# A change to a kernel

A Trainium2 kernel in raw Bass. Each change is traced through the code before it is run; then its result is given, and at the end why.

## The inputs

From the reference program:

~~~python
kernel_name = 'mk_xattn_ffn_d1_seqx_r4_a8d2b6'
~~~

The reference program's inputs, by name, type and shape:

~~~text
x: float32 [16, 256, 256]
ctx_1024: float32 [16, 77, 256]
L0_xattn_w_q: float32 [256, 256]
L0_xattn_b_q: float32 [256]
L0_xattn_w_k: float32 [256, 256]
L0_xattn_b_k: float32 [256]
L0_xattn_w_v: float32 [256, 256]
L0_xattn_b_v: float32 [256]
L0_xattn_w_o: float32 [256, 256]
L0_xattn_b_o: float32 [256]
L0_ffn_router_w: float32 [256, 8]
L0_ffn_gate_w: float32 [8, 256, 1024]
L0_ffn_up_w: float32 [8, 256, 1024]
L0_ffn_down_w: float32 [8, 1024, 256]
~~~

## The kernel

This version passes the check below. Parts that the changes do not touch are left out, as marked.

~~~python
from contextlib import ExitStack
import numpy as np
import concourse.bass as bass
from concourse import mybir
from concourse.alu_op_type import AluOpType as ALU
F32 = mybir.dt.float32
F16 = mybir.dt.float16
I32 = mybir.dt.int32
U32 = mybir.dt.uint32
ACT = mybir.ActivationFunctionType
AX = mybir.AxisListType
P = 128
B, S, D = 16, 256, 256
KS = 77
H, DK = 16, 16
E, F = 8, 1024
T = B * S
KC = D // P
NT = S // P
FC = F // P
HG = 4
UNITS = NT * H // HG
VW = DK + 1
EPS = 1e-5
WS = 32.0
# ... lines 26 to 40 stand in the diff
ROUTE = 3
STAGES = 6
SCATTER = 2 * NT * 16
class At:
# ... lines 45 to 50 left out
    def value(self, per, k=0):
        n = per * self.plus + k
        return n if self.reg is None else self.reg * (per * self.times) + n
def after(eng, sem, value):
    if not isinstance(value, int) or value > 0:
        eng.wait_ge(sem, value)
def apart(eng, passed):
    eng.sem_inc(passed, 1)
def build(nc, x, ctx_t, w_q, b_q, w_k, b_k, w_v, b_v, w_o, b_o, router_w, gate_w, up_w, down_w, out):
    rows_dram = nc.dram_tensor("expert_rows", (E * REGION, RW), F32, kind="Internal").ap()
    x_tiles = x.rearrange("(b t p) d -> b p t d", t=NT, p=P)
    out_tiles = out[0:T, :].rearrange("(b t p) d -> b p t d", t=NT, p=P)
    with ExitStack() as stack:
        def sb(name, shape, dt=F32):
            return stack.enter_context(nc.sbuf_tensor(name, shape, dt))
        def bank(name):
            return stack.enter_context(nc.psum_tensor(name, [P, 512], F32))
        def sem(name):
            return stack.enter_context(nc.semaphore(name))
        ident = sb("ident", [P, P])
        ident16 = sb("ident16", [P, P], F16)
        before = sb("before", [P, P], F16)
        ones16 = sb("ones16", [P, P], F16)
        minus16 = sb("minus16", [P, P], F16)
        head_mask = sb("head_mask", [P, P // DK], F16)
        expert_i = sb("expert_i", [P, E], I32)
# ... lines 77 to 83 stand in the diff
        r_stage = sb("r_stage", [P, KC, E])
        r_hi = sb("r_hi", [P, KC, E], F16)
        r_lo = sb("r_lo", [P, KC, E], F16)
# ... lines 87 to 90 left out
        bv = sb("bv", [KS, D])
        bv32 = sb("bv32", [KS, D])
        bo = sb("bo", [P, D])
        xin = sb("xin", [P, NT, D])
        xn = sb("xn", [P, NT, D])
# ... lines 96 to 125 left out
        rows = sb("rows", [P, 2, NT, RW])
        expl = sb("expl", [P, NT, E])
        top = sb("top", [P, NT, E])
        top_at = sb("top_at", [P, NT, E], U32)
        pick = sb("pick", [P, NT, 2, E])
        both16 = sb("both16", [P, NT, E], F16)
# ... lines 132 to 136 left out
        slot_of = sb("slot_of", [P, NT, 2, E])
        slot_f = sb("slot_f", [P, NT, 2])
        slot_u = sb("slot_u", [P, 2, NT, 2], U32)
# ... lines 140 to 168 stand in the diff
        ps_att, ps_a, ps_r, ps_c = banks[4:8]
        ps_logits = ps_r[:, 0:NT * E].rearrange("p (t e) -> p t e", t=NT)
        ps_ranks = [ps_r[:, (NT + n) * E:(NT + n + 1) * E] for n in range(NT + 1)]
        ps_rank_pair = ps_r[:, NT * E:2 * NT * E].rearrange("p (t e) -> p t e", t=NT)
# ... lines 173 to 180 stand in the diff
        e_in = sem("e_in")
        w_hi_ready = sem("w_hi_ready")
        w_lo_ready = sem("w_lo_ready")
        bias_ready = sem("bias_ready")
        const_base = sem("const_base")
        const_ready = sem("const_ready")
# ... lines 187 to 243 left out
        counted = sem("counted")
        tables_ready = sem("tables_ready")
        pad_out = sem("pad_out")
# ... lines 247 to 254 stand in the diff
        h_hi_ready = sem("h_hi_ready")
        h_lo_ready = sem("h_lo_ready")
        y_made = sem("y_made")
        meta_ready = sem("meta_ready")
        y_ready = sem("y_ready")
        added = sem("added")
        e_hi_ready = sem("e_hi_ready")
        e_lo_ready = sem("e_lo_ready")
        block = stack.enter_context(nc.Block())
        def load_expert(eng, e):
            for m, w in enumerate((gate_w, up_w)):
                eng.dma_start(e_stage[:, m * KC * F:(m + 1) * KC * F].rearrange("p (c f) -> p c f", c=KC),
                              w[bass.ds(e, 1), :, :].rearrange("a (c p) f -> p (a c) f", p=P)).then_inc(e_in, 16)
            eng.dma_start(e_stage[:, 2 * KC * F:].rearrange("p (c d) -> p c d", c=FC),
                          down_w[bass.ds(e, 1), :, :].rearrange("a (c p) d -> p (a c) d", p=P)).then_inc(e_in, 16)
        def batches(eng, body):
# ... lines 271 to 275 left out
            for first in range(B, B + STAGES - 1):
                body(*[At(first - stage) if first - stage < B else None for stage in range(STAGES)])
        def early_pieces(c, r):
            return range(EARLY) if r and not c else ()
        def unit(c, b, a, u):
            at, v = (c, u + UNITS) if u < 0 else (b, u) if u < UNITS else (a, u - UNITS)
            return (at, v) if at else None
        def low_done(eng, i, u):
            back, v = divmod(u, UNITS)
            on_act = v in LOW_ON_ACT
            done = [w for w in range(v + 1) if (w in LOW_ON_ACT) == on_act]
            per = len(LOW_ON_ACT) if on_act else UNITS - len(LOW_ON_ACT)
# ... lines 288 to 301 stand in the diff
                sp.dma_start(w_stage[:, n, :, :], w.rearrange("(c p) e -> p c e", p=P)).then_inc(w_in, 16)
            sp.dma_start(xin[:], x_tiles[0]).then_inc(x_in, 16)
            sp.dma_start(cx[:], ctx_t[0].rearrange("(c p) k -> p c k", p=P)).then_inc(cx_in, 16)
# ... lines 305 to 310 left out
            load_expert(sp, 0)
            def load_a(j):
                after(sp, xn_ready, j.value(NT))
                sp.dma_start(xin[:], x_tiles[bass.ds(j.value(1), 1)].rearrange("a p t d -> p (a t) d")).then_inc(x_in, 16)
                after(sp, cx_lo_ready, j.value(1))
                sp.dma_start(cx[:], ctx_t[bass.ds(j.value(1), 1)].rearrange("a (c p) k -> p (a c) k", p=P)).then_inc(cx_in, 16)
            def store_c(j):
                after(sp, x2_ready, j.value(1, 1))
                sp.dma_start(out_tiles[bass.ds(j.value(1), 1)].rearrange("a p t d -> p (a t) d"), x2[:]).then_inc(x2_out, 16)
            def load_c(j):
                after(sp, x2_ready, j.value(1))
                sp.dma_start(xres[:], x_tiles[bass.ds(j.value(1), 1)].rearrange("a p t d -> p (a t) d")).then_inc(xres_in, 16)
            load_a(At(1))
            load_a(At(2))
            with sp.Fori(0, B - 3) as k:
                load_a(At(3, k, 1))
                store_c(At(0, k, 1))
                load_c(At(1, k, 1))
            for j in range(B - 3, B):
                store_c(At(j))
# ... lines 331 to 369 stand in the diff
            def three(dst, a_hi, a_lo, b_hi, b_lo, chunks):
                for c in range(chunks):
                    pe.matmul(dst, a_hi(c), b_hi(c), start=c == 0, stop=False)
                    pe.matmul(dst, a_hi(c), b_lo(c), start=False, stop=False)
                    mm = pe.matmul(dst, a_lo(c), b_hi(c), start=False, stop=c == chunks - 1)
                return mm
            def turn_x(j):
                after(pe, xn_ready, j.value(NT, NT))
                after(pe, kv_full, j.value(KC + 1, KC + 1))
                for t in range(NT):
                    for c in range(KC):
                        mm = pe.transpose(ps_a[:, c * S + t * P:c * S + (t + 1) * P], xn[:, t, c * P:(c + 1) * P], ident[:])
                mm.then_inc(xt_turned, 1)
# ... lines 383 to 391 left out
            def project_q(j):
                after(pe, xt_lo_ready, j.value(1, 1))
                for m in range(KC):
                    mm = three(ps_a[:, m * S:(m + 1) * S],
                               lambda c: w_hi[:, 0, c, m * P:(m + 1) * P], lambda c: w_lo[:, 0, c, m * P:(m + 1) * P],
                               lambda c: xt_hi[:, c, :], lambda c: xt_lo[:, c, :], KC)
                mm.then_inc(q_made, 1)
            def score(i, par, u):
                t, v = divmod(u, UNITS // NT)
                m, half = divmod(v, 2)
# ... lines 402 to 409 left out
            def turn_probs(i, u):
                after(pe, exp_ready, i.value(UNITS, u + 1))
                low_done(pe, i, u - 2)
                for h in range(HG):
                    mm = pe.matmul(ps_probs[u % 2][0:KS, h * P:(h + 1) * P], probs[:, u % 2, h, :], ident[:], is_transpose=True,
# ... lines 415 to 420 left out
            def weigh_values(i, par, u):
# ... lines 422 to 427 left out
                for g in range(HG):
                    h = v * HG + g
                    mm = three(ps_att[:, h * VW:(h + 1) * VW],
# ... lines 431 to 433 left out
            def turn_att(j):
                after(pe, att_ready, j.value(NT, NT))
                after(pe, x2_ready, j.value(1))
                for t in range(NT):
                    for c in range(KC):
                        mm = pe.transpose(ps_c[:, c * S + t * P:c * S + (t + 1) * P], att[:, t, c * P:(c + 1) * P], ident[:])
                mm.then_inc(at_turned, 1)
            def project_o(j):
                after(pe, at_lo_ready, j.value(1, 1))
                for t in range(NT):
                    mm = three(ps_c[:, t * D:(t + 1) * D],
# ... lines 445 to 447 left out
            def turn_x2(r, par):
                after(pe, row_ready, r.value(2, 2))
                after(pe, slots_ready, r.value(1))
                parts = rows[:, par, :, 0:D].bitcast(F16)
                for c in range(KC):
                    for l in range(2):
                        for t in range(NT):
                            mm = pe.transpose(ps_x2t[:, c, l, t * P:(t + 1) * P],
                                              parts[:, t, l * D + c * P:l * D + (c + 1) * P], ident16[:])
                mm.then_inc(x2_turned, 1)
            def router(r):
                after(pe, x2t_ready, r.value(1, 1))
                for t in range(NT):
                    mm = three(ps_logits[:, t, :],
                               lambda c: x2t[:, c, 0, t * P:(t + 1) * P], lambda c: x2t[:, c, 1, t * P:(t + 1) * P],
                               lambda c: r_hi[:, c, :], lambda c: r_lo[:, c, :], KC)
                mm.then_inc(logits_made, 1)
# ... lines 465 to 471 left out
            pe.wait_ge(const_ready, 10)
            pe.wait_ge(w_lo_ready, 5)
            def body(n, a, b, c, r, z):
                extra = {0: [(z, ranks)],
                         1: [(a, turn_x), (c, turn_att)],
                         2: [(a, project_q)],
                         3: [(c, project_o)],
                         4: [(r, lambda r: turn_x2(r, r.plus % 2))],
                         5: [(r, router)],
                         7: [(n, project_kv)]}
                for u in range(UNITS):
                    if at := unit(c, b, a, u + 2):
                        score(at[0], at[0].plus % 2, at[1])
                    if (at := unit(c, b, a, u - 1)) and at[1] in LOW_ON_ACT:
                        take_high(*at)
                    if at := unit(c, b, a, u - 2):
                        weigh_values(at[0], at[0].plus % 2, at[1])
                    if b:
                        turn_probs(b, u)
                    for at, stage in extra.get(u, []):
                        if at:
                            stage(at)
# ... lines 494 to 559 stand in the diff
                act.wait_ge(w_in, 64)
                act.activation(w_hi[:, n, :, :], w_stage[:, n, :, :], ACT.Copy, scale=WS).then_inc(w_hi_ready, 1)
            act.wait_ge(r_in, 80)
            act.activation(r_hi[:], r_stage[:], ACT.Copy, scale=WS).then_inc(w_hi_ready, 1)
            act.wait_ge(bias_ready, 3)
            def split_x(j):
                after(act, xt_turned, j.value(1, 1))
                after(act, q_made, j.value(1))
                act.activation(xt_hi[:].rearrange("p c s -> p (c s)"), ps_a[:], ACT.Copy).then_inc(xt_hi_ready, 1)
# ... lines 569 to 574 left out
            def exponentials(i, u):
                after(act, shifted, i.value(UNITS, u + 1))
                act.activation(probs[:, u % 2, :, :], probs[:, u % 2, :, :], ACT.Exp, scale=S_SCALE).then_inc(exp_ready, 1)
            def split_probs(i, u):
                after(act, p_turned, i.value(UNITS, u + 1))
                after(act, pv_made, i.value(UNITS, u - 1))
                act.activation(pt_hi[:, u % 2, :], ps_probs[u % 2][0:KS, :], ACT.Copy).then_inc(pt_hi_ready, 1)
            def split_att(j):
                after(act, at_turned, j.value(1, 1))
                after(act, o_made, j.value(1))
                act.activation(at_hi[:].rearrange("p c s -> p (c s)"), ps_c[:], ACT.Copy).then_inc(at_hi_ready, 1)
            def copy_x2(r):
                after(act, x2_turned, r.value(1, 1))
                act.activation(x2t[:].rearrange("p c l s -> p (c l s)"), ps_x2t[:].rearrange("p c l s -> p (c l s)"),
                               ACT.Copy).then_inc(x2t_ready, 1)
            def split_weights(e, parity, n):
                cols = slice(n * PIECE, (n + 1) * PIECE)
                act.activation(e_hi[:, parity, cols], e_stage[:, cols], ACT.Copy, scale=WS).then_inc(e_hi_ready, 1)
            def split_early(pieces):
                act.wait_ge(e_in, 48)
                for n in pieces:
                    split_weights(0, 0, n)
            def router_exp(r):
                after(act, shift_ready, r.value(1, 1))
                act.activation(expl[:], expl[:], ACT.Exp, scale=1.0 / WS).then_inc(expl_ready, 1)
            def low_probs(i, u):
                after(act, p_rest, i.value(len(LOW_ON_ACT), of_act(u)))
                act.activation(pt_lo[:, u % 2, :], ps_probs[u % 2][0:KS, :], ACT.Copy).then_inc(lo_by_act, 1)
            def norm(j, which, src, dst, used, per, ready, m):
                after(act, ln, m.value(LN_STEPS, LN_STEPS))
                after(act, used, j.value(per))
                for t in range(NT):
                    at = which * NT + t
                    act.activation(dst[:, t, :], src[:, t, :], ACT.Identity, bias=ln_bias[:, at:at + 1],
                                   scale=ln_rstd[:, at:at + 1]).then_inc(ready, 1)
            def body(n, a, b, c, r, z):
                m = a or (r and r + 3)
                early = early_pieces(c, r)
                extra = {0: [(a, lambda j: norm(j, 0, xin, xn, xt_turned, 1, xn_ready, m))],
                         1: [(a, split_x), (c, split_att)],
                         2: [(r, lambda j: norm(j, 1, x2, x2n, row_ready, 2, x2n_ready, m))],
                         3: [(a, lambda j: split_q(j, j.plus % 2))],
                         4: [(early, split_early), (r, copy_x2)],
                         7: [(r, router_exp)]}
                for u in range(UNITS):
                    if (at := unit(c, b, a, u - 1)) and at[1] in LOW_ON_ACT:
                        low_probs(*at)
                    if at := unit(c, b, a, u + 1):
                        exponentials(*at)
                    if b:
                        split_probs(b, u)
                    for at, stage in extra.get(u, []):
                        if at:
# ... lines 628 to 659 stand in the diff
                return ap.unsqueeze(2)
            for n in range(4):
                dve.wait_ge(w_hi_ready, n + 1)
                dve.scalar_tensor_tensor(w_lo[:, n, :, :].rearrange("p c e -> p (c e)"),
                                         w_stage[:, n, :, :].rearrange("p c e -> p (c e)"), WS,
                                         w_hi[:, n, :, :].rearrange("p c e -> p (c e)"), ALU.mult, ALU.subtract).then_inc(w_lo_ready, 1)
            dve.wait_ge(w_hi_ready, 5)
            dve.scalar_tensor_tensor(r_lo[:], r_stage[:], WS, r_hi[:], ALU.mult, ALU.subtract).then_inc(w_lo_ready, 1)
            dve.wait_ge(r_in, 80)
            for full, scaled in ((bq, bq32), (bk, bk32), (bv, bv32)):
                dve.tensor_scalar(scaled[:], full[:], WS, None, ALU.mult).then_inc(bias_ready, 1)
            dve.memset(ln_mv[:], 0.0).then_inc(bias_ready, 1)
            dve.wait_ge(const_ready, 10)
# ... lines 673 to 680 left out
            def statistics(m, n, c):
# ... lines 682 to 684 left out
                def step(ins):
                    nonlocal done
                    ins.then_inc(ln, 1)
                    done += 1
# ... lines 689 to 781 left out
            def route_top(r):
                done = 0
                def step(ins):
                    nonlocal done
                    ins.then_inc(route, 1)
                    done += 1
# ... lines 788 to 808 left out
            def combine_weights(r, par):
                after(dve, expl_ready, r.value(1, 1))
                done = 0
                def step(ins):
                    nonlocal done
                    ins.then_inc(route_w, 1)
                    done += 1
# ... lines 816 to 827 left out
            def take_slots(r, par):
                after(dve, ranks_made, r.value(1, 1))
                done = 0
                def step(ins):
                    nonlocal done
                    ins.then_inc(route_s, 1)
                    done += 1
# ... lines 835 to 849 left out
            def low_weights(e, parity, n):
                cols = slice(n * PIECE, (n + 1) * PIECE)
                dve.wait_ge(e_hi_ready, e * PIECES + (n + 1))
                dve.scalar_tensor_tensor(e_lo[:, parity, cols], e_stage[:, cols], WS, e_hi[:, parity, cols],
                                         ALU.mult, ALU.subtract).then_inc(e_lo_ready, 1)
# ... lines 855 to 857 left out
            def body(n, a, b, c, r, z):
# ... lines 859 to 863 left out
                def finish(chain):
                    for _ in chain:
                        pass
# ... lines 867 to 885 left out
                for u in range(UNITS):
# ... lines 887 to 903 left out
                    for at, stage in outer.get(u, []):
                        if at:
                            stage(at)
                            between()
                while under_way:
                    under_way = [chain for chain in under_way if next(chain, False) is None]
            batches(dve, body)
            dve.wait_ge(slots_ready, B)
            done = 0
            def step(ins):
                nonlocal done
                ins.then_inc(counted, 1)
                done += 1
# ... lines 917 to 985 stand in the diff
            pool.memset(ident16[:], 0.0).then_inc(const_base, 1)
            pool.memset(minus16[:], 0.0).then_inc(const_base, 1)
            pool.memset(before[:], 1.0).then_inc(const_base, 1)
            pool.memset(head_mask[:], 1.0).then_inc(const_base, 1)
            pool.memset(pads[:], 0.0).then_inc(const_base, 1)
            pool.wait_ge(const_base, 6)
            pool.affine_select(out=ident[:], in_=ident[:], compare_op=ALU.not_equal, fill=1.0, base=0,
                               pattern=[[-1, P]], channel_multiplier=1).then_inc(const_ready, 1)
            pool.affine_select(out=ident16[:], in_=ident16[:], compare_op=ALU.not_equal, fill=1.0, base=0,
                               pattern=[[-1, P]], channel_multiplier=1).then_inc(const_ready, 1)
            pool.affine_select(out=minus16[:], in_=minus16[:], compare_op=ALU.not_equal, fill=-1.0, base=0,
                               pattern=[[-1, P]], channel_multiplier=1).then_inc(const_ready, 1)
            pool.affine_select(out=before[:], in_=before[:], compare_op=ALU.is_ge, fill=0.0, base=-1,
                               pattern=[[1, P]], channel_multiplier=-1).then_inc(const_ready, 1)
            pool.affine_select(out=head_mask[:], in_=head_mask[:], compare_op=ALU.is_ge, fill=0.0, base=0,
                               pattern=[[-DK, P // DK]], channel_multiplier=1).then_inc(const_base, 1)
            pool.wait_ge(const_base, 7)
            pool.affine_select(out=head_mask[:], in_=head_mask[:], compare_op=ALU.is_ge, fill=0.0, base=DK - 1,
                               pattern=[[DK, P // DK]], channel_multiplier=-1).then_inc(const_ready, 1)
            pool.memset(ones16[:], 1.0).then_inc(const_ready, 1)
# ... lines 1006 to 1018 stand in the diff
                apart(pool, passed)
                pool.tensor_copy(cx_hi[:], cx[:]).then_inc(cx_hi_ready, 1)
                after(pool, cx_hi_ready, j.value(1, 1))
                pool.tensor_tensor(cx_lo[:], cx[:], cx_hi[:], ALU.subtract).then_inc(cx_lo_ready, 1)
            def split_kv(j, par):
                after(pool, kv_full, j.value(KC + 1, KC + 1))
                after(pool, kd_ready, j.value(1))
                apart(pool, passed)
# ... lines 1027 to 1029 left out
                apart(pool, passed)
                pool.tensor_copy(v_parts[:, par, 0, :, 0:DK], v_heads).then_inc(v_part, 1)
                after(pool, k_part, j.value(2, 1))
                pool.tensor_tensor(k_parts[:, 1, :, :], k_full[:], k_parts[:, 0, :, :], ALU.subtract).then_inc(k_part, 1)
                after(pool, v_part, j.value(2, 1))
                pool.tensor_tensor(v_parts[:, par, 1, :, 0:DK], v_heads, v_parts[:, par, 0, :, 0:DK], ALU.subtract).then_inc(v_part, 1)
            def spread_keys(j, par):
                after(pool, k_part, j.value(2, 2))
                heads = P // DK
                pool.tensor_tensor(k_diag[:, par].rearrange("p l c h k -> p (l c) h k"),
                                   k_parts[:].rearrange("p l c k -> p (l c) k").unsqueeze(2).broadcast_to([P, 2 * KC, heads, KS]),
                                   head_mask[:].unsqueeze(1).unsqueeze(3).broadcast_to([P, 2 * KC, heads, KS]),
                                   ALU.mult).then_inc(kd_ready, 1)
            def add_bias(j):
                after(pool, xres_in, j.value(16, 16))
                pool.tensor_tensor(xres[:], xres[:], bo[:].unsqueeze(1).broadcast_to([P, NT, D]), ALU.add).then_inc(xb_ready, 1)
            def make_rows(j, par):
                after(pool, scattered, j.value(SCATTER, -SCATTER))
                parts = rows[:, par, :, 0:D].bitcast(F16)
                apart(pool, passed)
                pool.tensor_copy(rows[:, par, :, RW - 1].bitcast(I32), token_i[:]).then_inc(row_ready, 1)
                after(pool, row_hi_ready, j.value(1, 1))
                after(pool, row_ready, j.value(2, 1))
                pool.tensor_tensor(parts[:, :, D:2 * D], x2n[:], parts[:, :, 0:D], ALU.subtract).then_inc(row_ready, 1)
                pool.tensor_scalar(token_i[:], token_i[:], float(S), None, ALU.add).then_inc(token_ready, 1)
                after(pool, token_ready, j.value(1, 1))
            def scatter(r, par):
# ... lines 1057 to 1060 left out
                for t in range(NT):
                    for k in range(2):
                        pool.indirect_dma_start(rows_dram, bass.IndirectOffsetOnAxis(slot_u[:, par, t, k:k + 1], 0),
                                                rows[:, par, t, :], None).then_inc(scattered, 16)
            def body(n, a, b, c, r, z):
                if a:
                    split_kv(a, a.plus % 2)
                if a:
                    spread_keys(a, a.plus % 2)
                if r:
                    make_rows(r, r.plus % 2)
                if n:
                    split_cx(n)
                if z:
                    scatter(z, z.plus % 2)
                if b:
                    add_bias(b)
# ... lines 1078 to 1095 stand in the diff
    g = {n: np.asarray(a) for n, a in inputs.items()}
    turned = lambda a: np.ascontiguousarray(np.swapaxes(a, -1, -2))
    columns = lambda a: a.reshape(KC, P).T
    arrays = {
        "x": np.ascontiguousarray(g["x"].reshape(T, D)),
# ... lines 1101 to 1115 left out
~~~

## The check

Each version is built for the chip and then run in the instruction-level simulator with its race detector on. The run must end, and the outputs must be finite and agree with the reference within bounds. A version can fail by a data race, a semaphore race, a deadlock, NaN or inf, wrong values, a read of memory that it has not written, or a refusal by the build. The simulator fills memory that was never written with NaN and refuses most reads of bytes that still belong to an earlier tile.

## Change 1, to the kernel above

~~~diff
--- before.py
+++ after.py
@@ -26,15 +26,20 @@
 S_SCALE = 1.0 / (WS * WS * 4.0)
 H_DOWN = 1.0 / 256.0
 TS = 256
-PAD = 2 * TS
+TILE = P
+LEAST = 4
+PAD = LEAST * TILE
+TILES = 2 * T // TILE + LEAST * E
 REGION = T + PAD
 RW = D + E + 1
 WCOLS = 3 * KC * F
 PIECE = 512
 PIECES = WCOLS // PIECE
 EARLY = 8
-PIECES_AT = (0, 3, 7, 9, 12)
-STEPS = FC // 2
+PIECES_AT = (0, 2, 4, 6, 8, 10, 12)
+PREPARING = 3
+STEPS = 2
+FS = FC // STEPS
 RSQRT_SEED = 0x5F3759DF
 LN_STEPS = 1 + 3 + 9 + 1
 LOW_ON_ACT = (0, 1, 2, 3, 4, 5, 6)
@@ -77,7 +82,7 @@
         expert_f = sb("expert_f", [P, E])
         region_i = sb("region_i", [P, E], I32)
         token_i = sb("token_i", [P, NT], I32)
-        pads = sb("pads", [P, 2, RW])
+        pads = sb("pads", [P, LEAST, RW])
         w_stage = sb("w_stage", [P, 4, KC, D])
         w_hi = sb("w_hi", [P, 4, KC, D], F16)
         w_lo = sb("w_lo", [P, 4, KC, D], F16)
@@ -140,29 +145,22 @@
         count_f = sb("count_f", [1, E])
         tiles_f = sb("tiles_f", [1, E])
         tiles_i = sb("tiles_i", [1, E], I32)
-        tiles_g = sb("tiles_g", [1, E])
-        base_a = sb("base_a", [1, E])
-        base_b = sb("base_b", [1, E])
-        base_i = sb("base_i", [1, E], I32)
         pad_i = sb("pad_i", [1, E], I32)
-        rest_f = sb("rest_f", [1, E])
-        rest_i = sb("rest_i", [1, E], I32)
-        spare_f = sb("spare_f", [1, E])
-        half_f = sb("half_f", [1, E])
-        half_i = sb("half_i", [1, E], I32)
+        rest_i = sb("rest_i", [1, 1], I32)
         e_stage = sb("e_stage", [P, WCOLS])
         e_hi = sb("e_hi", [P, 2, WCOLS], F16)
         e_lo = sb("e_lo", [P, 2, WCOLS], F16)
-        raw = sb("raw", [P, 2, RW])
-        tail_in = sb("tail_in", [P, 2, E + 1])
-        xg = sb("xg", [P, KC, 2, TS], F16)
+        raw = sb("raw", [P, RW])
+        tail_in = sb("tail_in", [P, E + 1])
+        xg = sb("xg", [P, KC, 2, TILE], F16)
         g_act = sb("g_act", [P, 2, 512])
         h_full = sb("h_full", [P, 2, 512])
-        h_hi = sb("h_hi", [P, FC, TS], F16)
-        h_lo = sb("h_lo", [P, FC, TS], F16)
-        w_row = sb("w_row", [P, 2])
-        tok_row = sb("tok_row", [P, 2], U32)
-        y_sb = sb("y_sb", [P, 2, D])
+        h_hi = sb("h_hi", [P, FC, TILE], F16)
+        h_lo = sb("h_lo", [P, FC, TILE], F16)
+        tail = sb("tail", [P, E + 1])
+        w_row = sb("w_row", [P, 1])
+        tok_row = sb("tok_row", [P, 1], U32)
+        y_sb = sb("y_sb", [P, D])
         banks = [bank(f"bank{n}") for n in range(8)]
         ps_score = [banks[0], banks[1]]
         ps_probs = [banks[2], banks[3]]
@@ -173,8 +171,8 @@
         ps_x2t = ps_r[:].bitcast(F16).rearrange("p (c l s) -> p c l s", c=KC, l=2)
         ps_gate = [banks[0], banks[1]]
         ps_up = [banks[2], banks[3]]
-        ps_y = [banks[4], banks[5]]
-        ps_xt = [banks[6 + c][:, 0:TS].bitcast(F16).rearrange("p (l s) -> p l s", l=2) for c in range(KC)]
+        ps_y = banks[4]
+        ps_xt = banks[6][:, 0:KC * TILE].bitcast(F16).rearrange("p (c l s) -> p c l s", c=KC, l=2)
         passed = sem("passed")
         w_in = sem("w_in")
         r_in = sem("r_in")
@@ -247,8 +245,8 @@
         raw_in = sem("raw_in")
         raw_free = sem("raw_free")
         xg_turned = sem("xg_turned")
-        xg_act = sem("xg_act")
-        xg_vec = sem("xg_vec")
+        xg_ready = sem("xg_ready")
+        tail_kept = sem("tail_kept")
         gu_made = sem("gu_made")
         silu_ready = sem("silu_ready")
         h_ready = sem("h_ready")
@@ -288,14 +286,11 @@
             after(eng, lo_by_act if on_act else lo_by_dve, i.value(per, per * back + len(done)))
         def of_act(u):
             return len([w for w in LOW_ON_ACT if w <= u])
-        def experts(eng, body, counts=None):
-            counts = tiles_i if counts is None else counts
-            with eng.Fori(0, E // 2) as pair:
-                for parity in range(2):
-                    e = pair * 2 + parity
-                    n = eng.value_load(counts[0:1, bass.ds(e, 1)], min_val=1, max_val=T // TS)
-                    first = eng.value_load(base_i[0:1, bass.ds(e, 1)], min_val=0, max_val=2 * T // TS + 2 * E)
-                    body(e, parity, first, n)
+        def pieces_at(j, s):
+            n = j * STEPS + s
+            return range(PIECES_AT[n], PIECES_AT[n + 1])
+        def tile_count(eng, e):
+            return eng.value_load(tiles_i[0:1, e:e + 1], min_val=LEAST, max_val=T // TILE)
         @block.sync
         def _(sp):
             for n, w in enumerate((w_q, w_k, w_v, w_o)):
@@ -331,39 +326,31 @@
                 if j + 1 < B:
                     load_c(At(j + 1))
             def pad_expert(e):
-                at = sp.value_load(pad_i[0:1, bass.ds(e, 1)], min_val=0, max_val=E * REGION - PAD)
-                for half in range(PAD // TS):
-                    sp.dma_start(rows_dram[bass.ds(at + half * TS, TS), :].rearrange("(s p) w -> p s w", p=P),
-                                 pads[:]).then_inc(pad_out, 16)
-            sp.wait_ge(tables_ready, 5)
+                at = sp.value_load(pad_i[0:1, e:e + 1], min_val=0, max_val=E * REGION - PAD)
+                sp.dma_start(rows_dram[bass.ds(at, PAD), :].rearrange("(s p) w -> p s w", p=P),
+                             pads[:]).then_inc(pad_out, 16)
+            sp.wait_ge(tables_ready, 3)
             sp.wait_ge(const_ready, 10)
             pad_expert(0)
             sp.wait_ge(scattered, SCATTER * B)
-            sp.wait_ge(pad_out, 16 * PAD // TS)
-            sp.dma_start(raw[:], rows_dram[0:TS, :].rearrange("(s p) w -> p s w", p=P)).then_inc(raw_in, 16)
-            sp.wait_ge(e_lo_ready, PIECES)
-            load_expert(sp, 1)
-            def load_rows(e, free, j):
-                sp.wait_ge(raw_free, free)
-                sp.dma_start(raw[:], rows_dram[bass.ds(e * REGION + j * TS, TS), :].rearrange(
-                    "(s p) w -> p s w", p=P)).then_inc(raw_in, 16)
-            def tiles(e, parity, first, rest):
-                pad_expert((e + 1) % E)
-                with sp.Fori(0, rest) as j:
-                    load_rows(e, first + j + 2, j + 1)
-                sp.wait_ge(e_lo_ready, e * PIECES + 2 * PIECES)
-                apart(sp, passed)
-                load_expert(sp, (e + 2) % E)
-                sp.wait_ge(pad_out, e * (16 * PAD // TS) + 2 * (16 * PAD // TS))
-                apart(sp, passed)
-                load_rows((e + 1) % E, first + rest + 2, 0)
-            experts(sp, tiles, rest_i)
-            total = sp.value_load(base_i[0:1, E - 1:E], min_val=0, max_val=2 * T // TS + 2 * E)
-            last = sp.value_load(tiles_i[0:1, E - 1:E], min_val=2, max_val=T // TS)
-            sp.wait_ge(pad_out, (E + 1) * 16 * PAD // TS)
-            sp.wait_ge(raw_in, (total + last) * 16 + 16)
+            sp.wait_ge(pad_out, 16)
+            sp.dma_start(raw[:], rows_dram[0:TILE, :]).then_inc(raw_in, 16)
+            first = 0
+            for e in range(E):
+                n = tile_count(sp, e)
+                if e + 1 < E:
+                    pad_expert(e + 1)
+                with sp.Fori(1, n) as j:
+                    sp.wait_ge(raw_free, first + j)
+                    sp.dma_start(raw[:], rows_dram[bass.ds(e * REGION + j * TILE, TILE), :]).then_inc(raw_in, 16)
+                first = sp.snap(first + n)
+                if e + 1 < E:
+                    sp.wait_ge(raw_free, first)
+                    sp.wait_ge(pad_out, (e + 2) * 16)
+                    sp.dma_start(raw[:], rows_dram[(e + 1) * REGION:(e + 1) * REGION + TILE, :]).then_inc(raw_in, 16)
+            sp.wait_ge(raw_in, first * 16)
             sp.wait_ge(x2_out, 16 * B)
-            sp.wait_ge(added, (total + last) * 32 + 16)
+            sp.wait_ge(added, first * 16 + 16)
             apart(sp, passed)
         @block.tensor
         def _(pe):
@@ -494,66 +481,56 @@
             batches(pe, body)
             def turn_rows(g):
                 pe.wait_ge(raw_in, g * 16 + 16)
-                parts = raw[:, :, 0:D].bitcast(F16)
+                parts = raw[:, 0:D].bitcast(F16)
                 for c in range(KC):
-                    for s in range(2):
-                        for l in range(2):
-                            mm = pe.transpose(ps_xt[c][:, l, s * P:(s + 1) * P],
-                                              parts[:, s, l * D + c * P:l * D + (c + 1) * P], ident16[:])
+                    for l in range(2):
+                        mm = pe.transpose(ps_xt[:, c, l, :], parts[:, l * D + c * P:l * D + (c + 1) * P], ident16[:])
                 mm.then_inc(xg_turned, 1)
-            def gate_up(g, parity, s, rows=TS):
+            def gate_up(g, parity, s):
                 if s == 0:
-                    pe.wait_ge(xg_act, g + 1)
-                    pe.wait_ge(xg_vec, g + 1)
-                if s >= 2:
-                    pe.wait_ge(h_ready, g * STEPS + (s - 1))
-                for k in range(2):
-                    f = 2 * s + k
-                    for m, dst in ((0, ps_gate[s % 2]), (1, ps_up[s % 2])):
+                    pe.wait_ge(xg_ready, g + 1)
+                for k in range(FS):
+                    f = s * FS + k
+                    for m, dst in ((0, ps_gate[s]), (1, ps_up[s])):
                         at = lambda c: m * KC * F + c * F + f * P
-                        mm = three(dst[:, k * TS:k * TS + rows],
+                        mm = three(dst[:, k * TILE:(k + 1) * TILE],
                                    lambda c: e_hi[:, parity, at(c):at(c) + P], lambda c: e_lo[:, parity, at(c):at(c) + P],
-                                   lambda c: xg[:, c, 0, 0:rows], lambda c: xg[:, c, 1, 0:rows], KC)
+                                   lambda c: xg[:, c, 0, :], lambda c: xg[:, c, 1, :], KC)
                 mm.then_inc(gu_made, 1)
-            def down(g, parity, s, rows=TS):
-                pe.wait_ge(h_lo_ready, g * STEPS + (s + 1))
+            def down(g, parity, s, back=0):
+                pe.wait_ge(h_lo_ready, g * STEPS + (s + 1 - back * STEPS))
                 if s == 0:
-                    pe.wait_ge(y_ready, g * 2 + 1)
-                for k in range(2):
-                    f = 2 * s + k
+                    after(pe, y_ready, g)
+                for k in range(FS):
+                    f = s * FS + k
                     at = 2 * KC * F + f * D
-                    for half in range(rows // P):
-                        lhs = [h[:, f, half * P:(half + 1) * P] for h in (h_hi, h_lo)]
-                        rhs = [w[:, parity, at:at + D] for w in (e_hi, e_lo)]
-                        pe.matmul(ps_y[half][:, 0:D], lhs[0], rhs[0], start=f == 0, stop=False)
-                        pe.matmul(ps_y[half][:, 0:D], lhs[0], rhs[1], start=False, stop=False)
-                        mm = pe.matmul(ps_y[half][:, 0:D], lhs[1], rhs[0], start=False, stop=f == FC - 1)
+                    pe.matmul(ps_y[:, 0:D], h_hi[:, f, :], e_hi[:, parity, at:at + D], start=f == 0, stop=False)
+                    pe.matmul(ps_y[:, 0:D], h_hi[:, f, :], e_lo[:, parity, at:at + D], start=False, stop=False)
+                    mm = pe.matmul(ps_y[:, 0:D], h_lo[:, f, :], e_hi[:, parity, at:at + D], start=False, stop=f == FC - 1)
                 if s == STEPS - 1:
                     mm.then_inc(y_made, 1)
+            def tile(g, parity, parity_before, follows, goes_on):
+                gate_up(g, parity, 0)
+                if follows:
+                    down(g, parity_before, 1, 1)
+                if goes_on:
+                    turn_rows(g + 1)
+                gate_up(g, parity, 1)
+                down(g, parity, 0)
+            counts = [tile_count(pe, e) for e in range(E)]
+            rest = pe.value_load(rest_i[:], min_val=LEAST - 1, max_val=T // TILE - 1)
             turn_rows(0)
-            pe.wait_ge(e_lo_ready, PIECES)
-            gate_up(0, 0, 0)
-            def tile(g, parity, parity_after, rows=TS):
-                gate_up(g, parity, 1, rows)
-                down(g, parity, 0, rows)
-                gate_up(g, parity, 2, rows)
-                down(g, parity, 1, rows)
-                turn_rows(g + 1)
-                gate_up(g, parity, 3, rows)
-                down(g, parity, 2, rows)
-                gate_up(g + 1, parity_after, 0)
-                down(g, parity, 3, rows)
-            def tiles(e, parity, first, rest):
-                half = pe.value_load(half_i[0:1, bass.ds(e, 1)], min_val=0, max_val=1)
-                with pe.Fori(0, rest) as j:
-                    tile(pe.snap(first + j), parity, parity)
-                pe.wait_ge(e_lo_ready, e * PIECES + 2 * PIECES)
-                last = pe.snap(first + rest)
-                with pe.If(half == 1):
-                    tile(last, parity, 1 - parity, P)
-                with pe.Else():
-                    tile(last, parity, 1 - parity)
-            experts(pe, tiles, rest_i)
+            first = 0
+            for e in range(E):
+                parity, last = e % 2, e == E - 1
+                pe.wait_ge(e_lo_ready, (e + 1) * PIECES)
+                tile(first, parity, 1 - parity, e > 0, True)
+                with pe.Fori(1, rest if last else counts[e]) as j:
+                    tile(pe.snap(first + j), parity, parity, True, True)
+                if last:
+                    tile(pe.snap(first + rest), parity, parity, True, False)
+                first = pe.snap(first + counts[e])
+            down(first, parity, 1, 1)
         @block.scalar
         def _(act):
             for n in range(4):
@@ -628,32 +605,33 @@
                             stage(at)
             batches(act, body)
             split_early(range(EARLY, PIECES))
-            act.wait_ge(xg_turned, 1)
-            act.activation(xg[:, 0, :, :], ps_xt[0], ACT.Copy).then_inc(xg_act, 1)
+            act.wait_ge(e_lo_ready, PIECES)
+            load_expert(act, 1)
             def silu_step(g, s):
                 act.wait_ge(gu_made, g * STEPS + (s + 1))
-                if s == STEPS - 1:
-                    act.wait_ge(xg_turned, g + 2)
-                    act.activation(xg[:, 0, :, :], ps_xt[0], ACT.Copy).then_inc(xg_act, 1)
-                act.activation(g_act[:, s % 2, :], ps_gate[s % 2][:], ACT.Silu, scale=1.0 / WS).then_inc(silu_ready, 1)
+                act.activation(g_act[:, s, :], ps_gate[s][:], ACT.Silu, scale=1.0 / WS).then_inc(silu_ready, 1)
                 act.wait_ge(h_ready, g * STEPS + (s + 1))
-                act.activation(h_hi[:, 2 * s:2 * s + 2, :].rearrange("p f t -> p (f t)"), h_full[:, s % 2, :],
+                act.activation(h_hi[:, s * FS:(s + 1) * FS, :].rearrange("p f t -> p (f t)"), h_full[:, s, :],
                                ACT.Copy).then_inc(h_hi_ready, 1)
-            def tile(g, e, parity, prepare):
-                for n, s in enumerate((1, 2, 3, 0)):
-                    silu_step(g if s else g + 1, s)
-                    if prepare:
-                        if n == 0:
-                            act.wait_ge(e_in, e * 48 + 96)
-                        for piece in range(PIECES_AT[n], PIECES_AT[n + 1]):
-                            split_weights(e + 1, 1 - parity, piece)
-            silu_step(0, 0)
-            def tiles(e, parity, first, n):
-                tile(first, e, parity, True)
-                with act.Fori(1, n) as j:
-                    tile(act.snap(first + j), e, parity, False)
-            experts(act, tiles)
-            act.wait_ge(e_in, 48 * (E + 2))
+            first = 0
+            for e in range(E):
+                n = tile_count(act, e)
+                prepare = PREPARING if e + 1 < E else 0
+                if prepare:
+                    act.wait_ge(e_in, 48 * (e + 2))
+                for j in range(prepare):
+                    for s in range(STEPS):
+                        silu_step(first + j if e == 0 else act.snap(first + j), s)
+                        for piece in pieces_at(j, s):
+                            split_weights(e + 1, 1 - e % 2, piece)
+                if e + 2 < E:
+                    act.wait_ge(e_lo_ready, (e + 2) * PIECES)
+                    load_expert(act, e + 2)
+                with act.Fori(prepare, n) as j:
+                    g = act.snap(first + j)
+                    for s in range(STEPS):
+                        silu_step(g, s)
+                first = act.snap(first + n)
         @block.vector
         def _(dve):
             def twos(ap):
@@ -917,69 +895,68 @@
                 dve.wait_ge(counted, done)
             step(dve.tensor_copy(count_f[:], region_i[0:1, :]))
             step(dve.tensor_tensor(count_f[:], next_row[0:1, :], count_f[:], ALU.subtract))
-            step(dve.tensor_scalar(tiles_f[:], count_f[:], float(TS - 1), 1.0 / TS, ALU.add, ALU.mult))
-            step(dve.tensor_scalar(tiles_f[:], tiles_f[:], (TS - 1) / (2.0 * TS), 2.0, ALU.subtract, ALU.max))
+            step(dve.tensor_scalar(tiles_f[:], count_f[:], float(TILE - 1), 1.0 / TILE, ALU.add, ALU.mult))
+            step(dve.tensor_scalar(tiles_f[:], tiles_f[:], (TILE - 1) / (2.0 * TILE), float(LEAST), ALU.subtract, ALU.max))
             dve.tensor_copy(tiles_i[:], tiles_f[:]).then_inc(tables_ready, 1)
             dve.tensor_copy(pad_i[:], next_row[0:1, :]).then_inc(tables_ready, 1)
-            dve.wait_ge(tables_ready, 2)
-            step(dve.tensor_copy(tiles_g[:], tiles_i[:]))
-            step(dve.memset(base_a[:], 0.0))
-            step(dve.tensor_copy(base_a[:, 1:E], tiles_g[:, 0:E - 1]))
-            src, dst = base_a, base_b
-            for by in (1, 2, 4):
-                step(dve.tensor_copy(dst[:, 0:by], src[:, 0:by]))
-                step(dve.tensor_tensor(dst[:, by:E], src[:, by:E], src[:, 0:E - by], ALU.add))
-                src, dst = dst, src
-            dve.tensor_copy(base_i[:], src[:]).then_inc(tables_ready, 1)
-            step(dve.tensor_scalar(rest_f[:], tiles_g[:], -1.0, None, ALU.add))
-            dve.tensor_copy(rest_i[:], rest_f[:]).then_inc(tables_ready, 1)
-            step(dve.scalar_tensor_tensor(spare_f[:], tiles_g[:], float(TS), count_f[:], ALU.mult, ALU.subtract))
-            step(dve.tensor_scalar(half_f[:], spare_f[:], float(TS - P), None, ALU.is_ge))
-            dve.tensor_copy(half_i[:], half_f[:]).then_inc(tables_ready, 1)
-            dve.wait_ge(tables_ready, 5)
-            dve.memset(w_row[:], 0.0).then_inc(raw_free, 1)
-            dve.memset(y_sb[:], 0.0).then_inc(y_ready, 1)
+            dve.tensor_scalar(rest_i[:], tiles_f[:, E - 1:E], -0.75, None, ALU.add).then_inc(tables_ready, 1)
             low_early(range(EARLY, PIECES))
-            def h_step(g, s):
-                if s == STEPS - 1:
-                    dve.wait_ge(gu_made, g * STEPS + STEPS)
-                    dve.wait_ge(xg_turned, g + 2)
-                    dve.tensor_copy(xg[:, 1, :, :], ps_xt[1]).then_inc(xg_vec, 1)
+            def take_rows(g):
+                dve.wait_ge(xg_turned, g + 1)
+                after(dve, gu_made, g * STEPS)
+                dve.tensor_copy(xg[:], ps_xt).then_inc(xg_ready, 1)
+                after(dve, tail_kept, g)
+                dve.tensor_copy(tail_in[:], raw[:, D:RW]).then_inc(raw_free, 1)
+            def keep_tail(g):
+                dve.wait_ge(raw_free, g + 1)
+                after(dve, meta_ready, g * 2)
+                dve.tensor_copy(tail[:], tail_in[:]).then_inc(tail_kept, 1)
+            def finish(g, e):
+                dve.wait_ge(added, g * 16)
+                dve.wait_ge(tail_kept, g)
+                dve.tensor_copy(tok_row[:], tail[:, E:E + 1].bitcast(U32)).then_inc(meta_ready, 1)
+                dve.tensor_copy(w_row[:], tail[:, e:e + 1]).then_inc(meta_ready, 1)
+                dve.wait_ge(meta_ready, g * 2)
+                dve.wait_ge(y_made, g)
+                dve.tensor_scalar(y_sb[:], ps_y[:, 0:D], w_row[:], 8.0 / WS, ALU.mult, ALU.mult).then_inc(y_ready, 1)
+            def combine(g, s):
                 dve.wait_ge(silu_ready, g * STEPS + (s + 1))
-                dve.scalar_tensor_tensor(h_full[:, s % 2, :], ps_up[s % 2][:], H_DOWN, g_act[:, s % 2, :],
+                dve.scalar_tensor_tensor(h_full[:, s, :], ps_up[s][:], H_DOWN, g_act[:, s, :],
                                          ALU.mult, ALU.mult).then_inc(h_ready, 1)
+            def low_h(g, s):
                 dve.wait_ge(h_hi_ready, g * STEPS + (s + 1))
-                dve.tensor_tensor(h_lo[:, 2 * s:2 * s + 2, :].rearrange("p f t -> p (f t)"), h_full[:, s % 2, :],
-                                  h_hi[:, 2 * s:2 * s + 2, :].rearrange("p f t -> p (f t)"), ALU.subtract).then_inc(h_lo_ready, 1)
-            def take_rows(g):
-                dve.tensor_copy(tail_in[:], raw[:, :, D:RW]).then_inc(raw_free, 1)
-            dve.wait_ge(xg_turned, 1)
-            dve.tensor_copy(xg[:, 1, :, :], ps_xt[1]).then_inc(xg_vec, 1)
+                dve.tensor_tensor(h_lo[:, s * FS:(s + 1) * FS, :].rearrange("p f t -> p (f t)"), h_full[:, s, :],
+                                  h_hi[:, s * FS:(s + 1) * FS, :].rearrange("p f t -> p (f t)"), ALU.subtract).then_inc(h_lo_ready, 1)
+            def tile(g, e, e_before, goes_on, pieces=((), ())):
+                combine(g, 0)
+                if e_before is not None:
+                    finish(g, e_before)
+                low_h(g, 0)
+                for piece in pieces[0]:
+                    low_weights(e + 1, 1 - e % 2, piece)
+                keep_tail(g)
+                if goes_on:
+                    take_rows(g + 1)
+                combine(g, 1)
+                low_h(g, 1)
+                for piece in pieces[1]:
+                    low_weights(e + 1, 1 - e % 2, piece)
             take_rows(0)
-            h_step(0, 0)
-            def tile(g, e, parity, prepare):
-                for n, s in enumerate((1, 2, 3, 0)):
-                    h_step(g if s else g + 1, s)
-                    if s == STEPS - 1:
-                        dve.wait_ge(added, g * 32 + 16)
-                        dve.wait_ge(raw_free, g + 2)
-                        dve.tensor_copy(tok_row[:], tail_in[:, :, E].bitcast(U32)).then_inc(meta_ready, 1)
-                        dve.tensor_copy(w_row[:], tail_in[:, :, bass.ds(e, 1)].rearrange("p s w -> p (s w)")).then_inc(meta_ready, 1)
-                        dve.wait_ge(meta_ready, g * 2 + 2)
-                        take_rows(g + 1)
-                    if s == 0:
-                        dve.wait_ge(y_made, g + 1)
-                        for half in range(2):
-                            dve.tensor_scalar(y_sb[:, half, :], ps_y[half][:, 0:D], w_row[:, half:half + 1], 8.0 / WS,
-                                              ALU.mult, ALU.mult).then_inc(y_ready, 1)
-                    if prepare:
-                        for piece in range(PIECES_AT[n], PIECES_AT[n + 1]):
-                            low_weights(e + 1, 1 - parity, piece)
-            def tiles(e, parity, first, n):
-                tile(first, e, parity, True)
-                with dve.Fori(1, n) as j:
-                    tile(dve.snap(first + j), e, parity, False)
-            experts(dve, tiles)
+            first = 0
+            for e in range(E):
+                n = tile_count(dve, e)
+                prepare = PREPARING if e + 1 < E else 1
+                for j in range(prepare):
+                    before_it = e if j else e - 1 if e else None
+                    tile(first + j if e == 0 else dve.snap(first + j), e, before_it, True,
+                         [pieces_at(j, s) for s in range(STEPS)] if e + 1 < E else ((), ()))
+                rest = n if e + 1 < E else dve.value_load(rest_i[:], min_val=LEAST - 1, max_val=T // TILE - 1)
+                with dve.Fori(prepare, rest) as j:
+                    tile(dve.snap(first + j), e, e, True)
+                if e == E - 1:
+                    tile(dve.snap(first + rest), e, e, False)
+                first = dve.snap(first + n)
+            finish(first, E - 1)
         @block.gpsimd
         def _(pool):
             pool.memset(ident[:], 0.0).then_inc(const_base, 1)
@@ -1006,13 +983,13 @@
             pool.iota(expert_i[:], pattern=[[1, E]], base=0, channel_multiplier=0).then_inc(const_ready, 1)
             pool.iota(region_i[:], pattern=[[REGION, E]], base=0, channel_multiplier=0).then_inc(const_ready, 1)
             pool.iota(token_i[:], pattern=[[P, NT]], base=0, channel_multiplier=1).then_inc(const_ready, 1)
-            pool.iota(pads[:, :, RW - 1].bitcast(I32), pattern=[[P, 2]], base=T, channel_multiplier=1).then_inc(const_ready, 1)
+            pool.iota(pads[:, :, RW - 1].bitcast(I32), pattern=[[0, LEAST]], base=T, channel_multiplier=1).then_inc(const_ready, 1)
             for par in range(2):
                 pool.memset(v_parts[:, par, 0, :, DK:VW], 1.0).then_inc(ones_set, 1)
                 pool.memset(v_parts[:, par, 1, :, DK:VW], 0.0).then_inc(ones_set, 1)
             pool.wait_ge(const_ready, 10)
             pool.wait_ge(ones_set, 4)
-            pool.dma_start(out[T:T + TS, :].rearrange("(s p) d -> p s d", p=P), pads[:, :, 0:D]).then_inc(added, 16)
+            pool.dma_start(out[T:T + TS, :].rearrange("(s p) d -> p s d", p=P), pads[:, 0:TS // P, 0:D]).then_inc(added, 16)
             def split_cx(j):
                 after(pool, cx_in, j.value(16, 16))
                 after(pool, kv_made, j.value(1))
@@ -1078,18 +1055,16 @@
             pool.wait_ge(r_in, 80)
             batches(pool, body)
             pool.wait_ge(x2_out, 16 * B)
-            pool.wait_ge(tables_ready, 5)
-            def tiles(e, parity, first, n):
-                with pool.Fori(0, n) as j:
-                    g = pool.snap(first + j)
-                    pool.wait_ge(added, g * 32 + 16)
-                    pool.wait_ge(meta_ready, g * 2 + 2)
-                    for half in range(2):
-                        pool.wait_ge(y_ready, g * 2 + (half + 2))
-                        apart(pool, passed)
-                        pool.indirect_dma_start(out, bass.IndirectOffsetOnAxis(tok_row[:, half:half + 1], 0),
-                                                y_sb[:, half, :], None, compute_op=ALU.add).then_inc(added, 16)
-            experts(pool, tiles)
+            pool.wait_ge(tables_ready, 3)
+            total = 0
+            for e in range(E):
+                total = pool.snap(total + tile_count(pool, e))
+            with pool.Fori(0, total) as g:
+                pool.wait_ge(added, g * 16 + 16)
+                pool.wait_ge(y_ready, g + 1)
+                apart(pool, passed)
+                pool.indirect_dma_start(out, bass.IndirectOffsetOnAxis(tok_row[:], 0),
+                                        y_sb[:], None, compute_op=ALU.add).then_inc(added, 16)
 def kernel(**inputs):
     import concourse.bacc as bacc
     from concourse.bass_utils import run_bass_kernel_spmd
~~~

### Trace

1. Hunks in order.
- Constants: `TILE=128`, `LEAST=4`, `PAD=512`, `STEPS=2`, `FS=4`, `PREPARING=3`, seven `PIECES_AT`.
- Buffers: `pads` grows to four slices; `raw`, `tail_in`, `xg`, `h_hi`, `h_lo`, `y_sb` shrink; `tail` is new; the base and half tables go.
- PSUM: `ps_y` is bank 4 alone; `ps_xt` is bank 6, fp32 columns 0 to 255.
- Semaphores: `xg_ready` and `tail_kept` replace `xg_act` and `xg_vec`.
- `experts` is replaced by `pieces_at` and `tile_count`.
- sync: static loop over experts, rows of 128; `load_expert` moves to scalar.
- tensor: new `turn_rows`, `gate_up`, `down`, `tile`; counts loaded up front.
- scalar: `PREPARING` tiles split the next weights.
- vector: shorter tables, `tables_ready` reaching 3; new `take_rows`, `keep_tail`, `finish`.
- gpsimd: pads iota, one flat scatter loop.

2. Shapes. `KC*TILE` = 256 fp32 columns, viewed as F16, are 512 = 2·2·128, matching `xg`. `FS*TILE` = 512 fill one bank, and `three` closes each column group before the next opens. `WCOLS` = 6144 gives 12 pieces; `PIECES_AT` with six steps ends at 12. Pads: `out[T:T+TS]` takes two slices of `pads`. These agree.

3. Raw rows. Tile g+1 is loaded after `sp.wait_ge(raw_free, first + j)`. For tile 1 that is 1, given by `take_rows(0)`, whose wait `xg_turned >= 1` also covers the tensor read of `raw`. For the last tile of expert 0 with n=4 the values are 3, then 4 for the next expert's first row. `pad_out` needs (e+2)·16, and pads e+1 were issued earlier on the same engine. This closes.

4. Does `gate_up(g, ., 0)` overwrite banks 0 and 2 while they are read, now that the `h_ready` wait has gone? It waits for `xg_ready` g+1, raised by `take_rows(g)`, placed after `low_h(g-1, 0)`, which waited for `h_hi_ready`, itself after `h_ready`. Banks 1 and 3: `down(g, parity_before, 1, 1)` precedes `gate_up(g, parity, 1)` and waits for `h_lo_ready` 2g, so combine of (g-1, 1) is done. For g=5 that is 10 = five tiles times two. Closed.

5. `h_hi[s]` reuse: silu of (g, 0) waits for `gu_made` 2g+1, and `gate_up(g, 0)` follows `down(g-1, 0)`. The Trainium skill's TensorE page says matmuls complete in program order, so the old reads are done. Same for s=1.

6. Weight halves. At the first tile of an expert, `down` of the previous tile still reads the other parity, pieces 10 and 11. The pieces split after step 0 are 0 and 1, gate columns; the earlier gate reads precede `gate_up(first, 0)`. Pieces 2 onward wait for `gu_made` 2·first+2, after that `down`. `e_stage` is reloaded after `e_lo_ready` (e+2)·12. Closed.

7. Output chain. `finish(g)` handles tile g-1: `added >= 16g` is the initial 16 plus scatters of tiles 0 to g-2; `tail_kept >= g`; `meta_ready >= 2g`; `y_made >= g`. For g=1: 16, 1, 2, 1. Pool trip 0 waits for `added` 16 and `y_ready` 1, trip 1 for 32 and 2. `down(g, ., 0)` waits for `y_ready` g before restarting bank 4. The last `finish(first, E - 1)` uses the total, and sync waits for `first * 16 + 16`. No cycle appears.

8. The counts: who writes `tiles_i` before each engine's first `value_load`? The writer is `dve.tensor_copy(tiles_i[:], tiles_f[:]).then_inc(tables_ready, 1)`.
- sync: `sp.wait_ge(tables_ready, 3)` precedes.
- gpsimd: `pool.wait_ge(tables_ready, 3)` precedes.
- vector: `take_rows(0)` waits for `xg_turned`, which follows `raw_in`, issued by sync after its tables wait.
- scalar: `act.wait_ge(e_lo_ready, PIECES)`; the last four of those increments come from vector instructions issued after the table writes. This is less direct than a wait on `tables_ready`, but it covers the table writes: the Trainium skill calls the VectorE queue strict FIFO.
- tensor: `counts = [tile_count(pe, e) for e in range(E)]` and `rest = pe.value_load(rest_i[:], ...)` stand before `turn_rows(0)`.

9. Is some tensor wait in front of those loads enough? Between `batches(pe, body)` and `counts = ...` the hunk has only function definitions, which emit nothing. `tile_count` holds only the `value_load`. The first wait after the batches is `pe.wait_ge(raw_in, g * 16 + 16)` inside `turn_rows(0)`, after the loads. In the old version `experts(pe, tiles, rest_i)` came after `turn_rows(0)`, so `raw_in` gave the order through sync's table wait. That order has been lost.

10. Could the batches themselves order it? The last batch leaves the tensor engine only `ranks` of stage z. The vector engine must then see `ranks_made`, run `take_slots`, pass `dve.wait_ge(slots_ready, B)` and go through several `counted` steps before it writes `tiles_i`. The tables depend on the tensor engine's last ranks, so no earlier tensor wait can cover them. The loads on the tensor queue are ready at once and run ahead. `tiles_i` and `rest_i` have no earlier writer in the printed lines. The read by tensor and the write by vector are unordered on every schedule, and the value read is the fill pattern.

11. A second look at `rest_i`: `tiles_f` before rounding lies from q+0.504 to q+1.496 for count 128q+r, and -0.75 gives up to q+0.746. If conversion rounds to nearest, as the half subtraction suggests, a last expert with r above 96 and enough tiles gets one trip too many. That depends on the data and on the conversion, and it comes later.

12. Weighing. The tile pipeline holds in steps 3 to 7. The certain fault is the tensor engine's unordered read of `tiles_i` and `rest_i`, met before any expert tile. It is also a read of unwritten bytes, so a bounds check on the loaded value could speak first; otherwise the garbage counts could lead to a hang. With the race detector on, the unordered pair of accesses should be reported when the vector engine writes the tables. The `rest_i` rounding ranks after that. The forecast is a data race.

Verdict before the run: it fails with a data race (chance of passing: 5 in 100).

### Result

The version read memory that it had not written, or went out of bounds.

~~~text
RuntimeError: Attempt to read data for sbuf tensor tiles_i (id: 78) accessed memory that's uninitialized
~~~

## Trying a fix

Steps 8 to 10: the uninitialized `tiles_i` (id: 78) is what `tile_count(pe, e)` reads before any tables wait. The repair supplies `tables_ready` 3 there, and on scalar, whose order was only indirect. Step 11's `-0.75` becomes `-1.0`, so `rest_i` equals the last count minus one.

~~~diff
--- before.py
+++ after.py
@@ -518,4 +518,5 @@
                 gate_up(g, parity, 1)
                 down(g, parity, 0)
+            pe.wait_ge(tables_ready, 3)
             counts = [tile_count(pe, e) for e in range(E)]
             rest = pe.value_load(rest_i[:], min_val=LEAST - 1, max_val=T // TILE - 1)
@@ -608,4 +609,5 @@
             act.wait_ge(e_lo_ready, PIECES)
             load_expert(act, 1)
+            act.wait_ge(tables_ready, 3)
             def silu_step(g, s):
                 act.wait_ge(gu_made, g * STEPS + (s + 1))
@@ -900,5 +902,5 @@
             dve.tensor_copy(tiles_i[:], tiles_f[:]).then_inc(tables_ready, 1)
             dve.tensor_copy(pad_i[:], next_row[0:1, :]).then_inc(tables_ready, 1)
-            dve.tensor_scalar(rest_i[:], tiles_f[:, E - 1:E], -0.75, None, ALU.add).then_inc(tables_ready, 1)
+            dve.tensor_scalar(rest_i[:], tiles_f[:, E - 1:E], -1.0, None, ALU.add).then_inc(tables_ready, 1)
             low_early(range(EARLY, PIECES))
             def take_rows(g):
~~~

All three `tables_ready` increments come from vector before it needs anything of the expert phase, so both new waits are met and every table read follows its write. With `-1.0` the tensor and vector trip counts match the number of tiles. The semaphore counts of the tile pipeline agree in the printed code. The remaining risk is a race or wrong value in that pipeline, which has not yet run. Chance of passing: 80 in 100.

The patched version passed the check.

The run confirms the three hunks together; none was tested alone, and nothing was run on a chip. The tensor wait cures the fault, since the loads now follow the table writes. It gives up only loading the counts before the tables are written, and the change stays whole. The scalar wait makes an indirect order explicit, so its need is not proven. Nor does the run show whether its data would have tripped over `-0.75`.

## Why change 1 failed

The check's stated rule decides the case: a read of memory that the version has not written fails it, and the printed lines give these tables no writer before the late vector writes. Before the change, `experts(pe, tiles, rest_i)` stood after `turn_rows(0)`, whose `raw_in` wait depended on a sync DMA issued after `sp.wait_ge(tables_ready, 5)`.

A chip would be harmed too (not run). The Trainium skill's architecture page says engines synchronize only through semaphores, and these counts set the tensor loop bounds and semaphore thresholds.

The trace in hindsight. Steps 8 to 10 found the right load and the missing wait. Step 12 went wrong: "the unordered pair of accesses should be reported when the vector engine writes the tables". It assumed that the run survives the read, although step 10 had already put the read ahead of the only printed writer. The refusal comes at the read, before a second access exists to form a pair, so the forecast should have been a read of unwritten memory.

Step 10's "the value read is the fill pattern" is imprecise too, because the read was refused. That the load comes first rests on the long `ranks_made` chain in front of the write, not on an enforced order.

Step 11's arithmetic holds if conversion rounds to nearest: adding -0.75 leaves up to q+0.746, and r from 97 to 128 rounds up. The patched version uses -1.0, giving q-0.496 to q+0.496, so it lacks that fault. The failing run stopped before testing it.

To carry over. When a change moves a register load ahead of the wait that ordered it indirectly, find the load's writer and a wait on the loading engine, before the load, that covers the write directly or through other engines. If there is none and the first write comes later in the run, expect an unwritten-read refusal at the load before any race report.
